# A change to a kernel

A Trainium2 kernel in raw Bass. Each change is traced through the code before it is run; then its result is given, and at the end why.

## The inputs

The reference program's inputs, by name, type and shape:

~~~text
L0_attn_hidden_states: float32 [2, 4096, 256]
L0_attn_Wq: float32 [256, 256]
L0_attn_Wk: float32 [256, 256]
L0_attn_Wv: float32 [256, 256]
L0_attn_Wo: float32 [256, 256]
L0_attn_norm_w: float32 [32]
L0_ffn_Wg: float32 [8, 256, 256]
L0_ffn_Wu: float32 [8, 256, 256]
L0_ffn_Wd: float32 [8, 256, 256]
L0_ffn_Wr: float32 [256, 8]
L0_ffn_temperature: float32 [1]
~~~

## The kernel

This version passes the check below. Parts that the changes do not touch are left out, as marked.

~~~python
import math
from contextlib import ExitStack
import concourse.bass as bass
from concourse import mybir
B, S, HID = 2, 4096, 256
H, D = 8, 32
E, INNER = 8, 256
P = 128
KT = HID // P
HG = H * D // P
HPG = H // HG
MT = INNER // P
ROWS = 256
BLOCKS = S // ROWS
# ... lines 15 to 21 stand in the diff
CENTER = 1.0 / math.e
LOWER = 0.5 - math.log(4.0 / 3.0)
UPPER = 0.5
TINY = 1e-8
# ... lines 26 to 48 stand in the diff
    [("ft", 0), ("ln2_add", 1), ("ln3_stats", 1)],
    [],
    [("ln3_apply", 1)],
    [("ft", 1)],
    [("ft_out", 0), ("ft_out", 1)],
    [],
]
# ... lines 56 to 76 stand in the diff
    [("ln2_apply", 1), ("ft", 0)],
    [("ln2_add", 1), ("ln3_stats", 1), ("ft_out", 0)],
    [("ln3_apply", 1)],
    [("ft", 1)],
    [("ft_out", 1)],
]
ROUTER = ("r",)
# ... lines 84 to 87 left out
N_PSUM = len(PSUM_STEPS)
def build_program(nc, x, wq_t, wkv_t, wo_t, norm_w, wg, wu, wd, wr, temperature, out):
    f32, f32r = mybir.dt.float32, mybir.dt.float32r
    ALU, ACT, AX = mybir.AluOpType, mybir.ActivationFunctionType, mybir.AxisListType
    ctx = ExitStack()
    with ctx:
        def sb(name, shape, dt=f32):
            return ctx.enter_context(nc.sbuf_tensor(name, shape, dt))
        def sem(name):
            return ctx.enter_context(nc.semaphore(name))
        w_hi = sb("w_hi", [P, 3 * E, 2, 256], f32r)
        w_lo = sb("w_lo", [P, 3 * E, 2, 256], f32r)
        wq_hi, wq_lo = sb("wq_hi", [P, KT, HID], f32r), sb("wq_lo", [P, KT, HID], f32r)
        wkv_hi, wkv_lo = sb("wkv_hi", [P, KT, 2 * HID], f32r), sb("wkv_lo", [P, KT, 2 * HID], f32r)
# ... lines 102 to 108 left out
        xs = sb("xs", [P, TILES, HID])
        rows = sb("rows", [P, TILES, HID])
        xt_hi, xt_lo = sb("xt_hi", [P, KT, TOK], f32r), sb("xt_lo", [P, KT, TOK], f32r)
        q_t = sb("q_t", [P, HG, TOK])
# ... lines 113 to 125 stand in the diff
        h_hi, h_lo = sb("h_hi", [P, 2, MT, TOK], f32r), sb("h_lo", [P, 2, MT, TOK], f32r)
        NSTAGE = 6
        late = sb("late", [P, NSTAGE * 512])
        h_f = late[:, 0:1024].rearrange("p (m n) -> p m n", m=MT)
# ... lines 130 to 134 left out
        rstd1, rstd2, rstd3, rstd4 = (sb(f"rstd{n}", [P, TILES]) for n in (1, 2, 3, 4))
        shift1, shift2, shift3, shift4 = (sb(f"shift{n}", [P, TILES]) for n in (1, 2, 3, 4))
# ... lines 137 to 144 stand in the diff
        rz = sb("rz", [P, TILES, 2, E])
        logit, tanh, inh = (sb(n, [P, TILES, E]) for n in ("logit", "tanh", "inh"))
# ... lines 147 to 161 stand in the diff
        out_stored = counter("out_stored", 32, 32)
        att_done = counter("att_done", N_PSUM)
        xn_ready = counter("xn_ready", 1)
        xt_hi_ready = counter("xt_hi_ready", KT)
        xt_ready = counter("xt_ready", KT)
        q_ready = counter("q_ready", HG)
# ... lines 168 to 174 stand in the diff
        rms_ready = counter("rms_ready", TILES)
        on_ready = counter("on_ready", TILES)
        su_read = counter("su_read", TILES)
        state_ready = counter("state_ready", TILES)
        ot_hi_ready = counter("ot_hi_ready", TILES)
        ot_ready = counter("ot_ready", TILES)
# ... lines 181 to 186 left out
        ft_hi_ready = counter("ft_hi_ready", 2)
# ... lines 188 to 192 left out
        tanh_ready = counter("tanh_ready", 1)
        dist_ready = counter("dist_ready", 1)
# ... lines 195 to 200 stand in the diff
        h_hi_ready = counter("h_hi_ready", 2 * E)
        h_lo_ready = counter("h_lo_ready", 2 * E)
        down_done = counter("down_done", 2 * E)
        down_read = counter("down_read", 2 * E)
        out_ready = counter("out_ready", 2)
        att_w_loaded = [sem(f"att_w_loaded{n}") for n in range(3)]
        small_loaded = sem("small_loaded")
        stage_loaded = [sem(f"stage_loaded{n}") for n in range(NSTAGE)]
        w_hi_ready = sem("w_hi_ready")
        w_ready = sem("w_ready")
        wo_scaled = sem("wo_scaled")
        wr_hi_ready = sem("wr_hi_ready")
# ... lines 213 to 218 stand in the diff
            base, offset = block
            value = offset * per_block + k + first
            if isinstance(base, int):
                if base * per_block + value > first:
                    eng.wait_ge(s, base * per_block + value)
            else:
                eng.wait_ge(s, base * per_block + value)
        READ_OUT = {ROUTER: (rz_copied, 1)}
        for n in range(KT):
            READ_OUT["xt", n] = (xt_ready, n + 1)
        for n in range(HG):
            READ_OUT["q", n] = (q_ready, n + 1)
# ... lines 231 to 238 stand in the diff
        for p in range(2):
            READ_OUT["wo", p] = (wo_copied, p + 1)
            READ_OUT["ft", p] = (ft_ready, p + 1)
        def psum_order(a):
# ... lines 243 to 250 stand in the diff
        def stage(u):
            n = (u + 4) % NSTAGE
            return n, late[:, 512 * n:512 * n + 512].rearrange("p (k n) -> p k n", k=2)
        wq_raw = late[:, 0:512].rearrange("p (k n) -> p k n", k=KT)
        wkv_raw = late[:, 512:1536].rearrange("p (k n) -> p k n", k=KT)
        wo_raw = late[:, 1536:2048].rearrange("p (k n) -> p k n", k=HG)
# ... lines 257 to 262 stand in the diff
            ts = slice(2 * p, 2 * p + 2)
            reach(eng, x1_copied, f, 1)
            reach(eng, fin_ready, f, p + 1)
            engine.tensor_tensor(x1_kept[:, ts, :], x1_kept[:, ts, :], fin[:, ts, :], ALU.add).then_inc(out_ready[0], 1)
        block_scope = ctx.enter_context(nc.Block())
        @block_scope.sync
        def _(sp):
# ... lines 270 to 277 left out
            sp.sem_inc(out_stored[0], out_stored[2])
# ... lines 279 to 300 left out
        def _(pe):
            def products(dst, pairs, before_low=None):
                terms = [(lhs, r_hi) for lhs_parts, (r_hi, _) in pairs for lhs in lhs_parts]
                low_terms = [(l_hi, r_lo) for (l_hi, _), (_, r_lo) in pairs]
                for n, (lhs, rhs) in enumerate(terms + low_terms):
                    if n == len(terms) and before_low:
                        before_low()
                    last = nc.tensor.matmul(dst, lhs, rhs, start=n == 0, stop=n == len(terms + low_terms) - 1)
                return last
# ... lines 310 to 316 stand in the diff
                else:
                    count, k = READ_OUT[PSUM_STEPS[N_PSUM - 2 + (number + N_PSUM) % 2]]
                    reach(pe, count, (a[0], a[1] - 1), k)
                if kind == "xt":
# ... lines 321 to 385 stand in the diff
                    p = step[1]
# ... lines 387 to 417 stand in the diff
            def attention(n, a):
                for step in STEPS[n]:
                    att_step(step, a)
            def first_expert(a, f):
                attention(0, a)
                for m in range(MT):
                    up(1, m, f)
                    if m > 0:
                        attention(2 * m, a)
# ... lines 427 to 444 stand in the diff
                up(0, 1, a)
                down(E - 1, 1, f)
            pe.wait_ge(const_ready, 1)
# ... lines 448 to 471 left out
        def _(act):
            def copy(dst, src):
                return nc.scalar.activation(dst, src, ACT.Copy)
            def ln_apply(n, k, a, dst, src, tiles, shift, rstd):
                reach(act, rstd_ready[n - 1], a, k)
                for t in tiles:
                    last = nc.scalar.activation(dst[:, t, :], src[:, t, :], ACT.Identity, bias=shift[:, t:t + 1],
                                                scale=rstd[:, t:t + 1])
                return last
            def normalise_x(a):
                ln_apply(1, 1, a, rows, xs, range(TILES), shift1, rstd1).then_inc(xn_ready[0], 1)
            def normalise_out(p, f):
                ln_apply(4, p + 1, f, fin, fin, range(2 * p, 2 * p + 2), shift4, rstd4).then_inc(fin_ready[0], 1)
            def att_step(step, a):
# ... lines 486 to 527 stand in the diff
                    ln_apply(2, p + 1, a, rows, rows, range(2 * p, 2 * p + 2), shift2, rstd2).then_inc(ln2_applied[0], 1)
                elif kind == "ln3_apply":
                    p = step[1]
# ... lines 531 to 537 stand in the diff
                reach(act, dist_ready, a, 0)
                nc.scalar.activation(tanh[:, :, :], logit[:, :, :], ACT.Tanh, scale=half_inv_t[:, 0:1])\
                    .then_inc(tanh_ready[0], 1)
            def keep_x1(f):
                reach(act, x1_ready, f, 2)
# ... lines 543 to 551 stand in the diff
                copy(h_hi[:, e % 2, m, :], h_f[:, m, :]).then_inc(h_hi_ready[0], 1)
            def attention(n, a, f=None):
                for step in STEPS[n]:
                    if step[0] == "keep_x1":
                        if f is not None:
                            keep_x1(f)
                    else:
                        att_step(step, a)
            def high_of_unit(u):
                n, raw = stage(u)
                act.wait_ge(stage_loaded[n], 16 * ((u // NSTAGE) + 1))
                copy(w_hi[:, u, :, :], raw).then_inc(w_hi_ready, 1)
            def first_expert(a, f, done):
# ... lines 565 to 574 left out
                silu(1, 1, f)
                if done is not None:
                    normalise_out(1, done)
                high(1, 1, f)
# ... lines 579 to 598 stand in the diff
                if more:
                    normalise_x((a[0], a[1] + 1))
                silu(0, 1, a)
# ... lines 602 to 604 left out
            copy(wq_hi[:, :, :], wq_raw).then_inc(w_hi_ready, 1)
            act.wait_ge(att_w_loaded[1], 16)
            copy(wkv_hi[:, :, :], wkv_raw).then_inc(w_hi_ready, 1)
            normalise_x((0, 0))
            act.wait_ge(wo_scaled, 1)
            copy(wo_hi[:, :, :], wo_raw).then_inc(w_hi_ready, 1)
# ... lines 611 to 613 left out
            nc.scalar.activation(wr_h0[:, :, E:2 * E], wr_raw[:, :, :], ACT.Copy, scale=0.0).then_inc(wr_hi_ready, 1)
# ... lines 615 to 643 left out
        def _(dve):
            def settle(ins):
                ins.then_inc(dve_own, 1)
                dve.wait_ge(dve_own, 1).then_inc(dve_own, -1)
            def low(dst, src, high_part):
                return nc.vector.tensor_tensor(dst, src, high_part.bitcast(f32), ALU.subtract)
            def ln_stats(n, src, tiles, bn, mv):
                for t in tiles:
                    last = nc.vector.bn_stats(bn[:, t, :], src[:, t, :])
                settle(last)
                for t in tiles:
                    last = nc.vector.bn_aggr(mv[:, t, :], bn[:, t, :])
                last.then_inc(moments_ready[n - 1][0], 1)
# ... lines 657 to 659 left out
            def att_step(step, a):
                kind = step[0]
# ... lines 662 to 684 stand in the diff
                    nc.vector.tensor_scalar(den2[:, :], o_sq[:, :, D], DENOM_EPS ** 2, RMS_EPS, ALU.max, ALU.mult)
                    settle(nc.vector.tensor_reduce(ssq[:, :], o_sq[:, :, 0:D], AX.X, ALU.add))
                    nc.vector.scalar_tensor_tensor(rms_in[:, :], ssq[:, :], 1.0 / D, den2[:, :], ALU.mult, ALU.add)\
                        .then_inc(rms_in_ready[0], 1)
                elif kind == "norm_apply":
# ... lines 690 to 693 left out
                    nc.vector.tensor_tensor(o_n[:, t % 2, :, :], o_sb[:, t % 2, :, 0:D],
                                            rms_f[:, t % 2, :].unsqueeze(2).broadcast_to([P, H, D]), ALU.mult)\
                        .then_inc(on_ready[0], 1)
# ... lines 697 to 704 stand in the diff
                    ln_stats(2, rows, range(2 * p, 2 * p + 2), bn2, mv2)
                elif kind == "ln2_add":
                    p = step[1]
                    ts = slice(2 * p, 2 * p + 2)
                    reach(dve, ln2_applied, a, p + 1)
                    reach(dve, x1_copied, a, 0)
                    nc.vector.tensor_tensor(x1[:, ts, :], rows[:, ts, :], xs[:, ts, :], ALU.add).then_inc(x1_ready[0], 1)
# ... lines 712 to 715 left out
                elif kind == "ft_out":
# ... lines 717 to 726 stand in the diff
                low(h_lo[:, e % 2, m, :], h_f[:, m, :], h_hi[:, e % 2, m, :]).then_inc(h_lo_ready[0], 1)
            def add_down(e, p, f):
                if e == 0:
# ... lines 730 to 736 stand in the diff
                        dst = fin if e == E - 1 else acc
                        last = nc.vector.scalar_tensor_tensor(dst[:, t, :], src, route[:, t, e:e + 1], acc[:, t, :],
                                                              ALU.mult, ALU.add)
                last.then_inc(down_read[0], 1)
# ... lines 741 to 743 left out
            def route_rank(a):
                shape = [P, TILES, E, E]
# ... lines 746 to 752 left out
                nc.vector.tensor_reduce(rank[:, :, :], nearer[:, :, :, :], AX.X, ALU.add).then_inc(rank_ready[0], 1)
# ... lines 754 to 771 left out
            def attention(n, a):
                for step in STEPS[n]:
                    att_step(step, a)
            LAG = 2
            def low_of_unit(u):
# ... lines 777 to 785 stand in the diff
            for g in range(HG):
                last = nc.vector.tensor_scalar(wo_raw[:, g, :], wo_raw[:, g, :], nw[:, g:g + 1], None, ALU.mult)
            last.then_inc(wo_scaled, 1)
            dve.wait_ge(w_hi_ready, 1)
            low(wq_lo[:, :, :], wq_raw, wq_hi[:, :, :]).then_inc(w_ready, 1)
            dve.wait_ge(w_hi_ready, 2)
            low(wkv_lo[:, :, :], wkv_raw, wkv_hi[:, :, :]).then_inc(w_ready, 1)
            dve.wait_ge(w_hi_ready, 3)
            low(wo_lo[:, :, :], wo_raw, wo_hi[:, :, :]).then_inc(w_ready, 1)
            dve.wait_ge(wr_hi_ready, 1)
            low(wr_hl[:, :, E:2 * E], wr_raw[:, :, :], wr_hl[:, :, 0:E]).then_inc(wr_ready, 1)
            settle(nc.vector.reciprocal(half_inv_t[:, :], temp[:, :]))
            nc.vector.tensor_scalar(half_inv_t[:, :], half_inv_t[:, :], 0.5, None, ALU.mult).then_inc(temp_ready, 1)
            dve.wait_ge(const_ready, 1)
            def first_expert(a, f, done):
# ... lines 801 to 803 left out
                low_hidden(1, 0, f)
                if done is not None:
                    out_stats(0, done)
                    out_stats(1, done)
                route_rank(f)
                route_weights(f)
                hidden(1, 1, f)
                low_hidden(1, 1, f)
                add_down(0, 0, f)
                add_down(0, 1, f)
# ... lines 814 to 836 stand in the diff
                    hidden(0, m, a)
                    low_hidden(0, m, a)
                    add_down(E - 1, m, f)
# ... lines 840 to 868 left out
        def _(pool):
            def settle(ins):
                ins.then_inc(pool_own, 1)
                pool.wait_ge(pool_own, 1).then_inc(pool_own, -1)
# ... lines 873 to 898 left out
            def router_logit(a):
                reach(pool, rz_copied, a, 1)
                nc.gpsimd.tensor_tensor(logit[:, :, :], rz[:, :, 0, :], rz[:, :, 1, :], ALU.add).then_inc(logit_ready[0], 1)
            def routing(a):
# ... lines 903 to 910 left out
                nc.gpsimd.tensor_tensor(dist[:, :, :], off[:, :, :], neg_off[:, :, :], ALU.add).then_inc(dist_ready[0], 1)
# ... lines 912 to 917 left out
            def attention(n, a):
                for step in STEPS[n]:
# ... lines 920 to 941 stand in the diff
                    att_step(step, (0, 0))
# ... lines 943 to 994 left out
~~~

## The check

Each version is built for the chip and then run in the instruction-level simulator with its race detector on. The run must end, and the outputs must be finite and agree with the reference within bounds. A version can fail by a data race, a semaphore race, a deadlock, NaN or inf, wrong values, a read of memory that it has not written, or a refusal by the build. The simulator fills memory that was never written with NaN and refuses most reads of bytes that still belong to an earlier tile.

## Change 1, to the kernel above

~~~diff
--- before.py
+++ after.py
@@ -15,7 +15,8 @@
 TILES = B * ROWS // P
 TOK = TILES * P
 VA = D + 1
-GV = HPG * VA
+C = 64
+PAIR = 2 * VA
 LN_EPS = 1e-5
 RMS_EPS = 1e-5
 DENOM_EPS = 1.0
@@ -26,23 +27,23 @@
 STEPS = [
     [("xt", 0), ("xt", 1)],
     [("kv", 0), ("q", 0)],
-    [("q", 1)],
-    [("kt", 0), ("kv", 1)],
-    [("s", 0, 0), ("s", 0, 1)],
-    [("kt", 1)],
-    [("o", 0), ("su", 0)],
-    [("s", 1, 0), ("s", 1, 1)],
-    [("kv", 2), ("keep_x1",), ("norm_stats", 0)],
-    [("kt", 2), ("o", 1), ("su", 1), ("norm_apply", 0)],
-    [("s", 2, 0), ("s", 2, 1)],
-    [("ot", 0), ("norm_stats", 1), ("kv", 3)],
-    [("kt", 3), ("o", 2), ("su", 2), ("norm_apply", 1)],
-    [("s", 3, 0), ("s", 3, 1)],
+    [("kv", 1), ("q", 1)],
+    [("kt", 0), ("su", 0)],
+    [("s", 0), ("kt", 1)],
+    [("su", 1)],
+    [("o", 0), ("s", 1)],
+    [("kv", 2), ("keep_x1",)],
+    [("kv", 3), ("norm_stats", 0)],
+    [("o", 1), ("kt", 2)],
+    [("su", 2), ("norm_apply", 0)],
+    [("s", 2), ("kt", 3), ("norm_stats", 1)],
+    [("ot", 0), ("su", 3)],
+    [("o", 2), ("s", 3), ("norm_apply", 1)],
     [("ot", 1), ("norm_stats", 2)],
-    [("o", 3), ("su", 3), ("norm_apply", 2), ("norm_stats", 3)],
-    [("wo", 0), ("ot", 2), ("norm_apply", 3)],
-    [("ln2_stats", 0)],
-    [("ln2_apply", 0), ("ot", 3)],
+    [("o", 3), ("norm_apply", 2)],
+    [("wo", 0), ("ot", 2), ("norm_stats", 3)],
+    [("norm_apply", 3), ("ln2_stats", 0)],
+    [("ot", 3), ("ln2_apply", 0)],
     [("ln2_add", 0), ("ln3_stats", 0)],
     [("wo", 1), ("ln3_apply", 0), ("ln2_stats", 1)],
     [("ln2_apply", 1)],
@@ -56,21 +57,21 @@
 FIRST_STEPS = [
     [("xt", 0), ("xt", 1)],
     [("kv", 0), ("q", 0)],
-    [("q", 1), ("kt", 0)],
-    [("kv", 1)],
-    [("s", 0, 0), ("s", 0, 1)],
-    [("kv", 2), ("kt", 1)],
-    [("o", 0), ("su", 0), ("norm_stats", 0)],
-    [("s", 1, 0), ("s", 1, 1)],
-    [("kv", 3), ("kt", 2), ("norm_apply", 0)],
-    [("o", 1), ("su", 1), ("norm_stats", 1)],
-    [("s", 2, 0), ("s", 2, 1)],
-    [("kt", 3), ("ot", 0), ("norm_apply", 1)],
-    [("o", 2), ("su", 2), ("norm_stats", 2)],
-    [("s", 3, 0), ("s", 3, 1)],
-    [("ot", 1), ("norm_apply", 2)],
-    [("o", 3), ("su", 3), ("norm_stats", 3)],
-    [("wo", 0), ("ot", 2)],
+    [("q", 1), ("kv", 1)],
+    [("kt", 0), ("su", 0)],
+    [("s", 0), ("kt", 1)],
+    [("kv", 2), ("su", 1)],
+    [("o", 0), ("s", 1)],
+    [("kv", 3), ("kt", 2), ("norm_stats", 0)],
+    [("o", 1)],
+    [("su", 2), ("norm_apply", 0)],
+    [("s", 2), ("kt", 3)],
+    [("norm_stats", 1)],
+    [("ot", 0), ("su", 3)],
+    [("o", 2), ("s", 3), ("norm_apply", 1)],
+    [("ot", 1), ("norm_stats", 2)],
+    [("o", 3), ("norm_apply", 2)],
+    [("wo", 0), ("ot", 2), ("norm_stats", 3)],
     [("norm_apply", 3), ("ln2_stats", 0), ("ot", 3), ("ln2_apply", 0)],
     [("wo", 1), ("ln2_add", 0), ("ln3_stats", 0)],
     [("ln2_stats", 1), ("ln3_apply", 0)],
@@ -113,13 +114,14 @@
         k_sb = sb("k_sb", [P, TILES, H * D])
         v_sb = sb("v_sb", [P, TILES, H, VA])
         kz = sb("kz", [P, HG, 2, P])
-        prob = sb("prob", [P, H, P])
-        fin = prob[:, :, :].rearrange("p (t a) n -> p t (a n)", t=TILES)
-        state = sb("state", [P, B, HG, GV])
-        state_add = sb("state_add", [P, HG, GV])
+        shared = sb("shared", [P, TILES * HID])
+        prob = shared[:, 0:H * C].rearrange("p (r n c) -> p r n c", r=2, c=C)
+        o_n = shared[:, H * C:H * C + 2 * H * D].rearrange("p (a h d) -> p a h d", a=2, h=H)
+        fin = shared[:, :].rearrange("p (t n) -> p t n", t=TILES)
+        state = sb("state", [P, B, 4, 2, HG * PAIR])
+        state_add = sb("state_add", [P, 2, 2, HG * PAIR])
         o_sb = sb("o_sb", [P, 2, H, VA])
         o_sq = sb("o_sq", [P, H, VA])
-        o_n = sb("o_n", [P, 2, H, D])
         ot_hi, ot_lo = (xt[:, 0, :].rearrange("p (a g n) -> p a g n", a=2, g=HG) for xt in (xt_hi, xt_lo))
         x1 = sb("x1", [P, TILES, HID])
         ft_hi, ft_lo = sb("ft_hi", [P, KT, TOK], f32r), sb("ft_lo", [P, KT, TOK], f32r)
@@ -137,8 +139,9 @@
         den2, ssq = sb("den2", [P, H]), sb("ssq", [P, H])
         rms_in, rms_f = sb("rms_in", [P, H]), sb("rms_f", [P, 2, H])
         ident = sb("ident", [P, P])
-        causal = sb("causal", [P, 1, P])
-        diag = sb("diag", [P, 1, HPG, VA])
+        causal = sb("causal", [P, 1, C])
+        pair_diag = sb("pair_diag", [P, 1, 2, HG * PAIR])
+        odd_even = sb("odd_even", [P, 2])
         before = sb("before", [P, 1, E, E])
         minus_half, minus_one = sb("minus_half", [P, H]), sb("minus_one", [P, TILES])
         euler = sb("euler", [P, TILES, E])
@@ -147,15 +150,16 @@
         off, neg_off, dist, zone, below = (sb(n, [P, TILES, E]) for n in ("off", "neg_off", "dist", "zone", "below"))
         expo, fallback, cube, rank = (sb(n, [P, TILES, E]) for n in ("expo", "fallback", "cube", "rank"))
         nearer, as_near = sb("nearer", [P, TILES, E, E]), sb("as_near", [P, TILES, E, E])
+        diag = as_near[:, :, :, :].rearrange("p t a b -> p (t a b)")[:, 0:HPG * VA].rearrange("p (j v) -> p j v", j=HPG)
         kinds = sb("kinds", [P, 2, TILES, E])
         sums, guarded, chosen = (sb(n, [P, 2, TILES]) for n in ("sums", "guarded", "chosen"))
         route = sb("route", [P, TILES, E])
         def bank(name):
             return ctx.enter_context(nc.psum_tensor(name, [P, 512], f32))
-        gate_ps = [bank(f"gate_ps{m}") for m in range(MT)]
+        gate_ps = bank("gate_ps")
         up_ps = [bank(f"up_ps{m}") for m in range(MT)]
-        down_ps = [bank(f"down_ps{p}") for p in range(2)]
-        att_ps = [bank(f"att_ps{n}") for n in range(2)]
+        down_ps = bank("down_ps")
+        att_ps = ctx.enter_context(nc.psum_tensor("att_ps", [P, 4, 512], f32))
         def counter(name, per_block, before_first=0):
             return sem(name), per_block, before_first
         x_loaded = counter("x_loaded", 32)
@@ -168,7 +172,7 @@
         k_ready = counter("k_ready", TILES)
         v_ready = counter("v_ready", TILES)
         kz_ready = counter("kz_ready", TILES)
-        prob_ready = counter("prob_ready", TILES * HG)
+        prob_ready = counter("prob_ready", TILES)
         o_copied = counter("o_copied", TILES)
         o_squared = counter("o_squared", TILES)
         rms_in_ready = counter("rms_in_ready", TILES)
@@ -195,6 +199,7 @@
         fallback_ready = counter("fallback_ready", 1)
         rank_ready = counter("rank_ready", 1)
         route_ready = counter("route_ready", 1)
+        gate_done = counter("gate_done", 2 * E)
         up_done = counter("up_done", 2 * E)
         silu_ready = counter("silu_ready", 2 * E)
         h_ready = counter("h_ready", 2 * E)
@@ -213,6 +218,7 @@
         wr_ready = sem("wr_ready")
         temp_ready = sem("temp_ready")
         const_ready = sem("const_ready")
+        quarters_begun = sem("quarters_begun")
         dve_own, pool_own = sem("dve_own"), sem("pool_own")
         def reach(eng, count, block, k):
             s, per_block, first = count
@@ -231,8 +237,7 @@
         for t in range(TILES):
             READ_OUT["kv", t] = (v_ready, t + 1)
             READ_OUT["kt", t] = (kz_ready, t + 1)
-            for g in range(HG):
-                READ_OUT["s", t, g] = (prob_ready, HG * t + g + 1)
+            READ_OUT["s", t] = (prob_ready, t + 1)
             READ_OUT["o", t] = (o_copied, t + 1)
             READ_OUT["su", t] = (su_read, t + 1)
             READ_OUT["ot", t] = (ot_ready, t + 1)
@@ -243,8 +248,9 @@
             return FIRST_PSUM_STEPS if isinstance(a[0], int) and a[0] + a[1] == 0 else PSUM_STEPS
         def number_of(step, a):
             return psum_order(a).index(step)
-        def att_bank(step, a):
-            return att_ps[number_of(step, a) % 2]
+        def att_half(step, a):
+            n = number_of(step, a) % 2
+            return att_ps[:, 2 * n:2 * n + 2, 0:256]
         UNITS = 3 * E
         def unit_src(u):
             return (wg, wu, wd)[u % 3][u // 3, :, :].rearrange("(k p) n -> p k n", p=P)
@@ -257,6 +263,10 @@
         ATT_W = 3
         def rows_of(dram, b, row):
             return dram[b, bass.ds(row, ROWS), :].rearrange("(c p) n -> p c n", p=P)
+        def halves(ap):
+            return ap.rearrange("p (a n) -> p a n", a=2)
+        def by_chunk(ap):
+            return ap.rearrange("p g (i c) -> p i g c", i=2)
         def tiles_of(tensor, b):
             return tensor[:, b:TILES:B, :]
         def out_add(engine, eng, p, f):
@@ -310,7 +320,7 @@
             def att_step(step, a):
                 if step not in PSUM_STEPS:
                     return
-                kind, dst, number = step[0], att_bank(step, a), number_of(step, a)
+                kind, dst, number = step[0], att_half(step, a), number_of(step, a)
                 if number >= 2:
                     count, k = READ_OUT[psum_order(a)[number - 2]]
                     reach(pe, count, a, k)
@@ -321,65 +331,81 @@
                     k = step[1]
                     reach(pe, xn_ready, a, 1)
                     for t in range(TILES):
-                        last = nc.tensor.transpose(dst[:, t * P:t * P + P], rows[:, t, k * P:k * P + P], ident[:, :])
+                        last = nc.tensor.transpose(dst[:, t // 2, t % 2 * P:t % 2 * P + P], rows[:, t, k * P:k * P + P],
+                                                   ident[:, :])
                 elif kind == "q":
                     g = step[1]
                     reach(pe, xt_ready, a, KT)
-                    last = products(dst[:, :], [((wq_hi[:, k, g * P:g * P + P], wq_lo[:, k, g * P:g * P + P]),
-                                                 (xt_hi[:, k, :], xt_lo[:, k, :])) for k in range(KT)])
+                    for n in range(2):
+                        c = slice(256 * n, 256 * n + 256)
+                        last = products(dst[:, n, :], [((wq_hi[:, k, g * P:g * P + P], wq_lo[:, k, g * P:g * P + P]),
+                                                        (xt_hi[:, k, c], xt_lo[:, k, c])) for k in range(KT)])
                 elif kind == "kv":
                     t = slice(step[1] * P, step[1] * P + P)
                     reach(pe, xt_ready, a, KT)
-                    last = products(dst[:, :], [((xt_hi[:, k, t], xt_lo[:, k, t]), (wkv_hi[:, k, :], wkv_lo[:, k, :]))
-                                                for k in range(KT)])
+                    for n in range(2):
+                        c = slice(256 * n, 256 * n + 256)
+                        last = products(dst[:, n, :], [((xt_hi[:, k, t], xt_lo[:, k, t]), (wkv_hi[:, k, c], wkv_lo[:, k, c]))
+                                                       for k in range(KT)])
                 elif kind == "kt":
                     t = step[1]
                     reach(pe, k_ready, a, t + 1)
                     for g in range(HG):
-                        last = nc.tensor.transpose(dst[:, g * P:g * P + P], k_sb[:, t, g * P:g * P + P], ident[:, :])
+                        last = nc.tensor.transpose(dst[:, g, 0:P], k_sb[:, t, g * P:g * P + P], ident[:, :])
                 elif kind == "s":
-                    t, half = step[1:]
-                    if half == 0:
-                        return
+                    t = step[1]
                     reach(pe, q_ready, a, HG)
                     reach(pe, kz_ready, a, t + 1)
+                    pe.sem_inc(quarters_begun, 1)
+                    for n in range(2 * HG):
+                        g, j = divmod(n, 2)
+                        for i in range(2):
+                            for r in range(2):
+                                half = slice(64 * r, 64 * r + 64)
+                                tok = t * P + C * i
+                                last = nc.tensor.matmul(dst[C * i:C * i + C, r, C * n:C * n + C],
+                                                        kz[half, g, j, C * i:C * i + C], q_t[half, g, tok:tok + C],
+                                                        start=True, stop=True)
+                elif kind == "o":
+                    t = step[1]
+                    reach(pe, prob_ready, a, t + 1)
+                    reach(pe, v_ready, a, t + 1)
+                    reach(pe, state_ready, a, t + 1)
+                    for i in range(2):
+                        for g in range(HG):
+                            tok = t * P + C * i
+                            nc.tensor.matmul(dst[C * g:C * g + C, i, 0:HPG * VA], q_t[:, g, tok:tok + C],
+                                             state[:, t % B, t // B * 2 + i, :, g * PAIR:g * PAIR + PAIR],
+                                             start=True, stop=False)
+                    for j in range(HPG):
+                        for g in range(HG):
+                            for i in range(2):
+                                chunk = slice(C * i, C * i + C)
+                                last = nc.tensor.matmul(dst[C * g:C * g + C, i, j * VA:j * VA + VA],
+                                                        prob[chunk, j // 2, 2 * g + j % 2, :], v_sb[chunk, t, g * HPG + j, :],
+                                                        start=False, stop=j == HPG - 1)
+                elif kind == "su":
+                    t = step[1]
+                    reach(pe, v_ready, a, t + 1)
+                    pe.sem_inc(quarters_begun, 1)
                     for g in range(HG):
-                        for j in range(2):
-                            for r in range(2):
-                                rows64 = slice(64 * r, 64 * r + 64)
-                                n = g * 2 + j
-                                last = nc.tensor.matmul(att_bank(("s", t, r), a)[:, n * P:n * P + P], kz[rows64, g, j, :],
-                                                        q_t[rows64, g, t * P:t * P + P], start=True, stop=True)
-                                if r == 0 and n == 3:
-                                    last.then_inc(att_done[0], 1)
-                elif kind == "o":
-                    t = step[1]
-                    reach(pe, prob_ready, a, HG * t + HG)
-                    reach(pe, v_ready, a, t + 1)
-                    reach(pe, state_ready, a, t - B + 1)
-                    for g in range(HG):
-                        nc.tensor.matmul(dst[:, g * GV:g * GV + GV], q_t[:, g, t * P:t * P + P], state[:, t % B, g, :],
-                                         start=True, stop=False)
-                        for j in range(HPG):
-                            h = g * HPG + j
-                            last = nc.tensor.matmul(dst[:, h * VA:h * VA + VA], prob[:, h, :], v_sb[:, t, h, :],
-                                                    start=False, stop=j == HPG - 1)
-                elif kind == "su":
-                    t = step[1]
-                    for g in range(HG):
-                        last = nc.tensor.matmul(dst[:, g * GV:g * GV + GV], k_sb[:, t, g * P:g * P + P],
-                                                v_sb[:, t, g * HPG:g * HPG + HPG, :], start=True, stop=True)
+                        for x in range(2):
+                            for i in range(2):
+                                chunk, c = slice(C * i, C * i + C), g * P + 64 * x
+                                h = g * HPG + 2 * x
+                                last = nc.tensor.matmul(dst[64 * x:64 * x + 64, i, g * PAIR:g * PAIR + PAIR],
+                                                        k_sb[chunk, t, c:c + 64], v_sb[chunk, t, h:h + 2, :],
+                                                        start=True, stop=True)
                 elif kind == "ot":
                     t = step[1]
                     reach(pe, on_ready, a, t + 1)
-                    for g in range(HG):
-                        last = nc.tensor.transpose(dst[:, g * P:g * P + P], o_n[:, t % 2, g * HPG:g * HPG + HPG, :],
-                                                   ident[:, :])
+                    for i in range(2):
+                        last = nc.tensor.transpose(dst[:, i, 0:P], o_n[:, t % 2, i * HPG:i * HPG + HPG, :], ident[:, :])
                 elif kind == "wo":
                     p = step[1]
                     reach(pe, ot_ready, a, 2 * p + 2)
                     for t in range(2):
-                        last = products(dst[:, t * HID:t * HID + HID],
+                        last = products(dst[:, t, :],
                                         [((ot_hi[:, t, g, :], ot_lo[:, t, g, :]), (wo_hi[:, g, :], wo_lo[:, g, :]))
                                          for g in range(HG)])
                 elif kind == "ft":
@@ -387,31 +413,32 @@
                     reach(pe, x1n_ready, a, p + 1)
                     for k in range(KT):
                         for t in range(2):
-                            c = (2 * k + t) * P
-                            last = nc.tensor.transpose(dst[:, c:c + P], rows[:, 2 * p + t, k * P:k * P + P], ident[:, :])
+                            last = nc.tensor.transpose(dst[:, k, t * P:t * P + P], rows[:, 2 * p + t, k * P:k * P + P], ident[:, :])
                 elif kind == "r":
                     reach(pe, ft_ready, a, 2)
                     for t in range(TILES):
-                        cols, ts = dst[:, t * 2 * E:(t + 1) * 2 * E], slice(t * P, t * P + P)
+                        cols, ts = dst[:, 0, t * 2 * E:(t + 1) * 2 * E], slice(t * P, t * P + P)
                         for k in range(KT):
                             nc.tensor.matmul(cols, ft_hi[:, k, ts], wr_hl[:, k, :], start=k == 0, stop=False)
                             last = nc.tensor.matmul(cols, ft_lo[:, k, ts], wr_h0[:, k, :], start=False, stop=k == KT - 1)
                 last.then_inc(att_done[0], 1)
             def up(e, m, f):
-                reach(pe, ft_hi_ready, f, 2)
-                reach(pe, h_ready, f, 2 * e + m - 1)
                 c = slice(m * P, m * P + P)
-                for n, dst in ((0, gate_ps[m]), (1, up_ps[m])):
-                    last = products(dst[:, :], [((w_hi[:, 3 * e + n, k, c], w_lo[:, 3 * e + n, k, c]),
+                def into(dst, n):
+                    return products(dst[:, :], [((w_hi[:, 3 * e + n, k, c], w_lo[:, 3 * e + n, k, c]),
                                                  (ft_hi[:, k, :], ft_lo[:, k, :])) for k in range(KT)],
                                     before_low=lambda: reach(pe, ft_ready, f, 2))
-                last.then_inc(up_done[0], 1)
+                reach(pe, ft_hi_ready, f, 2)
+                reach(pe, silu_ready, f, 2 * e + m)
+                into(gate_ps, 0).then_inc(gate_done[0], 1)
+                reach(pe, h_ready, f, 2 * e + m - 1)
+                into(up_ps[m], 1).then_inc(up_done[0], 1)
             def down(e, p, f):
                 reach(pe, h_lo_ready, f, 2 * e + 2)
-                reach(pe, down_read, f, 2 * e + p - 1)
+                reach(pe, down_read, f, 2 * e + p)
                 for t in range(2):
                     c = slice((2 * p + t) * P, (2 * p + t) * P + P)
-                    last = products(down_ps[p][:, t * HID:t * HID + HID],
+                    last = products(down_ps[:, t * HID:t * HID + HID],
                                     [((h_hi[:, e % 2, m, c], h_lo[:, e % 2, m, c]),
                                       (w_hi[:, 3 * e + 2, m, :], w_lo[:, 3 * e + 2, m, :])) for m in range(MT)])
                 last.then_inc(down_done[0], 1)
@@ -427,18 +454,12 @@
                     down(0, m, f)
                     attention(2 * m + 1, a)
             def rest(a, f):
-                for e in range(2, E - 1):
+                for e in range(2, E):
                     for m in range(MT):
                         up(e, m, f)
                         attention(4 * e - 4 + 2 * m, a)
                         down(e - 1, m, f)
                         attention(4 * e - 3 + 2 * m, a)
-                up(E - 1, 0, f)
-                up(E - 1, 1, f)
-                down(E - 2, 0, f)
-                for n in range(4 * E - 8, 4 * E - 4):
-                    attention(n, a)
-                down(E - 2, 1, f)
                 up(0, 0, a)
                 att_step(ROUTER, a)
                 down(E - 1, 0, f)
@@ -486,42 +507,41 @@
                 kind = step[0]
                 if step in PSUM_STEPS and kind not in ("s", "su", "ft"):
                     reach(act, att_done, a, number_of(step, a) + 1)
-                    src = att_bank(step, a)
+                    src = att_half(step, a)
                 if kind == "xt":
-                    copy(xt_hi[:, step[1], :], src[:, :]).then_inc(xt_hi_ready[0], 1)
+                    copy(halves(xt_hi[:, step[1], :]), src).then_inc(xt_hi_ready[0], 1)
                 elif kind == "q":
-                    copy(q_t[:, step[1], :], src[:, :]).then_inc(q_ready[0], 1)
+                    copy(halves(q_t[:, step[1], :]), src).then_inc(q_ready[0], 1)
                 elif kind == "kv":
                     t = step[1]
-                    copy(k_sb[:, t, :], src[:, 0:HID]).then_inc(k_ready[0], 1)
-                    copy(v_sb[:, t, :, 0:D], src[:, HID:2 * HID].rearrange("p (h d) -> p h d", h=H))\
+                    copy(k_sb[:, t, :], src[:, 0, :]).then_inc(k_ready[0], 1)
+                    copy(v_sb[:, t, :, 0:D], src[:, 1, :].rearrange("p (h d) -> p h d", h=H))\
                         .then_inc(v_ready[0], 1)
                 elif kind == "kt":
-                    for j in range(HPG):
-                        r = slice(j * D, j * D + D)
-                        last = copy(kz[r, :, j % 2, :], src[r, 0:HG * P].rearrange("p (g s) -> p g s", g=HG))
+                    for j in range(2):
+                        last = nc.scalar.activation(kz[:, :, j, :], src[:, :, 0:P], ACT.Copy, scale=odd_even[:, j:j + 1])
                     last.then_inc(kz_ready[0], 1)
                 elif kind == "o":
                     t = step[1]
                     reach(act, on_ready, a, t - 1)
-                    copy(o_sb[:, t % 2, :, :], src[:, 0:H * VA].rearrange("p (h v) -> p h v", h=H))\
+                    copy(o_sb[:, t % 2, :, :].rearrange("p (i j) v -> p i (j v)", i=2), src[:, :, 0:HPG * VA])\
                         .then_inc(o_copied[0], 1)
                     reach(act, rms_in_ready, a, t)
                     reach(act, o_copied, a, t + 1)
                     nc.scalar.activation(o_sq[:, :, :], o_sb[:, t % 2, :, :], ACT.Square).then_inc(o_squared[0], 1)
                 elif kind == "ot":
                     t = step[1]
-                    copy(ot_hi[:, t % 2, :, :], src[:, 0:HG * P].rearrange("p (g n) -> p g n", g=HG))\
+                    copy(by_chunk(ot_hi[:, t % 2, :, :]), src[:, :, 0:P].rearrange("p i (g c) -> p i g c", g=HG))\
                         .then_inc(ot_hi_ready[0], 1)
                 elif kind == "wo":
                     p = step[1]
-                    copy(rows[:, 2 * p:2 * p + 2, :], src[:, :].rearrange("p (t n) -> p t n", t=2))\
+                    copy(rows[:, 2 * p:2 * p + 2, :], src)\
                         .then_inc(wo_copied[0], 1)
                 elif kind == "ft_out":
                     p = step[1]
                     reach(act, att_done, a, number_of(("ft", p), a) + 1)
                     reach(act, up_done, a, 0)
-                    copy(ft_hi[:, :, p * 2 * P:(p + 1) * 2 * P], att_bank(("ft", p), a)[:, :].rearrange("p (k n) -> p k n", k=KT))\
+                    copy(ft_hi[:, :, p * 2 * P:(p + 1) * 2 * P], att_half(("ft", p), a))\
                         .then_inc(ft_hi_ready[0], 1)
                 elif kind == "ln2_apply":
                     p = step[1]
@@ -531,7 +551,7 @@
                     ln_apply(3, p + 1, a, rows, x1, range(2 * p, 2 * p + 2), shift3, rstd3).then_inc(x1n_ready[0], 1)
                 elif kind == "r":
                     reach(act, logit_ready, a, 0)
-                    copy(rz[:, :, :, :], src[:, 0:TILES * 2 * E].rearrange("p (t a e) -> p t a e", t=TILES, a=2))\
+                    copy(rz[:, :, :, :], src[:, 0, 0:TILES * 2 * E].rearrange("p (t a e) -> p t a e", t=TILES, a=2))\
                         .then_inc(rz_copied[0], 1)
             def router_tanh(a):
                 reach(act, logit_ready, a, 1)
@@ -543,9 +563,9 @@
                 reach(act, out_stored, f, 0)
                 copy(x1_kept[:, :, :], x1[:, :, :]).then_inc(x1_copied[0], 1)
             def silu(e, m, f):
-                reach(act, up_done, f, 2 * e + m + 1)
+                reach(act, gate_done, f, 2 * e + m + 1)
                 reach(act, h_lo_ready, f, 2 * e + m - 1)
-                nc.scalar.activation(h_f[:, m, :], gate_ps[m][:, :], ACT.Silu).then_inc(silu_ready[0], 1)
+                nc.scalar.activation(h_f[:, m, :], gate_ps[:, :], ACT.Silu).then_inc(silu_ready[0], 1)
             def high(e, m, f):
                 reach(act, h_ready, f, 2 * e + m + 1)
                 reach(act, down_done, f, 2 * e - 2)
@@ -579,20 +599,12 @@
                 if a is not None:
                     attention(3, a, f)
             def rest(a, f, more=True):
-                for e in range(2, E - 1):
+                for e in range(2, E):
                     for m in range(MT):
                         silu(e, m, f)
                         attention(4 * e - 4 + 2 * m, a, f)
                         high(e, m, f)
                         attention(4 * e - 3 + 2 * m, a, f)
-                silu(E - 1, 0, f)
-                high(E - 1, 0, f)
-                attention(4 * E - 8, a, f)
-                attention(4 * E - 7, a, f)
-                silu(E - 1, 1, f)
-                attention(4 * E - 6, a, f)
-                high(E - 1, 1, f)
-                attention(4 * E - 5, a, f)
                 silu(0, 0, a)
                 att_step(ROUTER, a)
                 high(0, 0, a)
@@ -662,23 +674,26 @@
                 if kind == "xt":
                     k = step[1]
                     reach(dve, xt_hi_ready, a, k + 1)
-                    low(xt_lo[:, k, :], att_bank(step, a)[:, :], xt_hi[:, k, :]).then_inc(xt_ready[0], 1)
+                    low(halves(xt_lo[:, k, :]), att_half(step, a), halves(xt_hi[:, k, :])).then_inc(xt_ready[0], 1)
                 elif kind == "s":
-                    t, r = step[1:]
+                    t = step[1]
                     reach(dve, att_done, a, number_of(step, a) + 1)
-                    nc.vector.tensor_tensor(prob[:, :, :].rearrange("p (g x) n -> p g x n", g=HG)[:, :, 2 * r:2 * r + 2, :],
-                                            att_bank(step, a)[:, :].rearrange("p (g x n) -> p g x n", g=HG, x=2),
-                                            causal[:, :, :].unsqueeze(1).broadcast_to([P, HG, 2, P]), ALU.mult)\
+                    nc.vector.tensor_tensor(prob[:, :, :, :], att_half(step, a).rearrange("p r (n c) -> p r n c", c=C),
+                                            causal[:, :, :].unsqueeze(1).broadcast_to([P, 2, 2 * HG, C]), ALU.mult)\
                         .then_inc(prob_ready[0], 1)
                 elif kind == "su":
                     t = step[1]
+                    b, n = t % B, t // B * 2
                     reach(dve, att_done, a, number_of(step, a) + 1)
-                    nc.vector.tensor_tensor(state_add[:, :, :], att_bank(step, a)[:, 0:HG * GV].rearrange("p (g v) -> p g v", g=HG),
-                                            diag[:, :, :, :].rearrange("p a j v -> p a (j v)").broadcast_to([P, HG, GV]),
-                                            ALU.mult).then_inc(su_read[0], 1)
+                    shape = [P, 2, 2, HG * PAIR]
+                    nc.vector.tensor_tensor(state_add[:, :, :, :],
+                                            att_half(step, a)[:, :, 0:HG * PAIR].unsqueeze(2).broadcast_to(shape),
+                                            pair_diag[:, :, :, :].broadcast_to(shape), ALU.mult).then_inc(su_read[0], 1)
                     reach(dve, su_read, a, t + 1)
-                    nc.vector.tensor_tensor(state[:, t % B, :, :], state[:, t % B, :, :], state_add[:, :, :], ALU.add)\
-                        .then_inc(state_ready[0], 1)
+                    settle(nc.vector.tensor_tensor(state[:, b, n + 1, :, :], state[:, b, n, :, :], state_add[:, 0, :, :],
+                                                   ALU.add))
+                    nc.vector.tensor_tensor(state[:, b, (n + 2) % 4, :, :], state[:, b, n + 1, :, :], state_add[:, 1, :, :],
+                                            ALU.add).then_inc(state_ready[0], 1)
                 elif kind == "norm_stats":
                     t = step[1]
                     reach(dve, o_squared, a, t + 1)
@@ -697,8 +712,8 @@
                 elif kind == "ot":
                     t = step[1]
                     reach(dve, ot_hi_ready, a, t + 1)
-                    low(ot_lo[:, t % 2, :, :], att_bank(step, a)[:, 0:HG * P].rearrange("p (g n) -> p g n", g=HG),
-                        ot_hi[:, t % 2, :, :]).then_inc(ot_ready[0], 1)
+                    low(by_chunk(ot_lo[:, t % 2, :, :]), att_half(step, a)[:, :, 0:P].rearrange("p i (g c) -> p i g c", g=HG),
+                        by_chunk(ot_hi[:, t % 2, :, :])).then_inc(ot_ready[0], 1)
                 elif kind == "ln2_stats":
                     p = step[1]
                     reach(dve, wo_copied, a, p + 1)
@@ -717,10 +732,11 @@
                     p = step[1]
                     c = slice(p * 2 * P, (p + 1) * 2 * P)
                     reach(dve, ft_hi_ready, a, p + 1)
-                    low(ft_lo[:, :, c], att_bank(("ft", p), a)[:, :].rearrange("p (k n) -> p k n", k=KT), ft_hi[:, :, c])\
+                    low(ft_lo[:, :, c], att_half(("ft", p), a), ft_hi[:, :, c])\
                         .then_inc(ft_ready[0], 1)
             def hidden(e, m, f):
                 reach(dve, silu_ready, f, 2 * e + m + 1)
+                reach(dve, up_done, f, 2 * e + m + 1)
                 nc.vector.tensor_tensor(h_f[:, m, :], h_f[:, m, :], up_ps[m][:, :], ALU.mult).then_inc(h_ready[0], 1)
             def low_hidden(e, m, f):
                 reach(dve, h_hi_ready, f, 2 * e + m + 1)
@@ -730,7 +746,7 @@
                     reach(dve, route_ready, f, 1)
                 reach(dve, down_done, f, 2 * e + p + 1)
                 for n in range(2):
-                    t, src = 2 * p + n, down_ps[p][:, n * HID:(n + 1) * HID]
+                    t, src = 2 * p + n, down_ps[:, n * HID:(n + 1) * HID]
                     if e == 0:
                         last = nc.vector.tensor_scalar(acc[:, t, :], src, route[:, t, e:e + 1], None, ALU.mult)
                     else:
@@ -777,9 +793,7 @@
                 dve.wait_ge(w_hi_ready, ATT_W + u + 1)
                 low(w_lo[:, u, :, :], stage(u)[1], w_hi[:, u, :, :]).then_inc(w_ready, 1)
             x_stats((0, 0))
-            for j in range(2):
-                nc.vector.memset(kz[:, :, j, :], 0.0)
-            nc.vector.memset(state[:, :, :, :], 0.0)
+            nc.vector.memset(state[:, :, 0, :, :], 0.0)
             settle(nc.vector.memset(v_sb[:, :, :, D:VA], 1.0))
             dve.wait_ge(small_loaded, 48)
             dve.wait_ge(att_w_loaded[2], 16)
@@ -814,23 +828,13 @@
                 if done is not None:
                     reach(dve, out_ready, done, 2)
             def rest(a, f, more=True):
-                for e in range(2, E - 1):
+                for e in range(2, E):
                     for m in range(MT):
                         hidden(e, m, f)
                         attention(4 * e - 4 + 2 * m, a)
                         low_hidden(e, m, f)
                         add_down(e - 1, m, f)
                         attention(4 * e - 3 + 2 * m, a)
-                hidden(E - 1, 0, f)
-                low_hidden(E - 1, 0, f)
-                attention(4 * E - 8, a)
-                attention(4 * E - 7, a)
-                hidden(E - 1, 1, f)
-                attention(4 * E - 6, a)
-                low_hidden(E - 1, 1, f)
-                attention(4 * E - 5, a)
-                add_down(E - 2, 0, f)
-                add_down(E - 2, 1, f)
                 if more:
                     x_stats((a[0], a[1] + 1))
                 for m in range(MT):
@@ -920,22 +924,27 @@
                     att_step(step, a)
             nc.gpsimd.memset(ident[:, :], 0.0)
             nc.gpsimd.memset(causal[:, :, :], 1.0)
-            nc.gpsimd.memset(diag[:, :, :, :], 1.0)
+            nc.gpsimd.memset(diag[:, :, :], 1.0)
             nc.gpsimd.memset(before[:, :, :, :], 1.0)
             nc.gpsimd.memset(minus_half[:, :], -0.5)
             nc.gpsimd.memset(minus_one[:, :], -1.0)
             settle(nc.gpsimd.memset(euler[:, :, :], math.e))
             nc.gpsimd.affine_select(out=ident[:, :], in_=ident[:, :], compare_op=ALU.not_equal, fill=1.0,
                                     base=0, pattern=[[-1, P]], channel_multiplier=1)
-            nc.gpsimd.affine_select(out=causal[:, 0, :], in_=causal[:, 0, :], compare_op=ALU.is_ge, fill=0.0,
-                                    base=0, pattern=[[1, P]], channel_multiplier=-1)
+            settle(nc.gpsimd.affine_select(out=causal[:, 0, :], in_=causal[:, 0, :], compare_op=ALU.is_ge, fill=0.0,
+                                           base=C, pattern=[[1, C]], channel_multiplier=-1))
+            nc.gpsimd.affine_select(out=causal[0:C, 0, :], in_=causal[0:C, 0, :], compare_op=ALU.is_ge, fill=0.0,
+                                    base=0, pattern=[[1, C]], channel_multiplier=-1)
             nc.gpsimd.affine_select(out=before[:, 0, :, :], in_=before[:, 0, :, :], compare_op=ALU.is_ge, fill=0.0,
                                     base=-1, pattern=[[1, E], [-1, E]], channel_multiplier=0)
-            settle(nc.gpsimd.affine_select(out=diag[:, 0, :, :], in_=diag[:, 0, :, :], compare_op=ALU.is_ge, fill=0.0,
+            settle(nc.gpsimd.affine_select(out=diag[:, :, :], in_=diag[:, :, :], compare_op=ALU.is_ge, fill=0.0,
                                            base=0, pattern=[[-D, HPG], [0, VA]], channel_multiplier=1))
-            nc.gpsimd.affine_select(out=diag[:, 0, :, :], in_=diag[:, 0, :, :], compare_op=ALU.is_ge, fill=0.0,
-                                    base=D - 1, pattern=[[D, HPG], [0, VA]], channel_multiplier=-1)\
-                .then_inc(const_ready, 1)
+            settle(nc.gpsimd.affine_select(out=diag[:, :, :], in_=diag[:, :, :], compare_op=ALU.is_ge, fill=0.0,
+                                           base=D - 1, pattern=[[D, HPG], [0, VA]], channel_multiplier=-1))
+            for g in range(HG):
+                nc.gpsimd.tensor_copy(pair_diag[:, 0, :, g * PAIR:g * PAIR + PAIR],
+                                      diag[:, :, :].rearrange("p (x j) v -> p x (j v)", x=2))
+            nc.gpsimd.tensor_tensor(odd_even[:, :], diag[:, 0:2, 0], diag[:, 2:4, 0], ALU.add).then_inc(const_ready, 1)
             x_root((0, 0))
             for steps in FIRST_STEPS:
                 for step in steps:
~~~

### Trace

1. The diff, in order.
- `C = 64` and `PAIR = 66` replace `GV`.
- STEPS and FIRST_STEPS are reordered. `("s", t)` loses its half, and `("su", t)` moves ahead of `("o", t)`; in STEPS `("su", 0)` now sits at index 3.
- SBUF: `shared` holds `prob`, `o_n` and `fin`. `state` becomes [P, B, 4, 2, 132] and `state_add` [P, 2, 2, 132]. `causal` is narrower, `pair_diag` and `odd_even` are new, and `diag` lies in `as_near`.
- PSUM: one `gate_ps`, two `up_ps`, one `down_ps`, four banks of `att_ps`.
- Semaphores: `prob_ready` counts TILES, `gate_done` and `quarters_begun` are new.
- PE: every att step uses `att_half`; `s`, `o`, `su` run in 64-row parts. `up` and `down` have new waits. `rest` runs e to E-1 uniformly.
- ACT, DVE: matching reads, a scaled `kt` copy, two-stage state. The `kz` memset goes and the `state` memset now covers only slot 0.
- Pool: new constants.

2. PSUM space: 1 + 2 + 1 + 4 = 8 banks, exactly what exists. Each `dst[:, n, :]` has 256 fp32 inside one bank.

3. SBUF grows: `state` +6336, `state_add` +1056, `pair_diag` +1056, `o_n` -2048, `diag` -528, `causal` -256, about 5.6 KB in all. The large tensors (weights 98304, wq/wkv/wo 16384, xs/rows/x1/q/k 20480, v 4224, xt/ft 16384, h 16384, late 12288, `acc` and `x1_kept` 8192 if they do not lie in `late`, and the rest) plus small ones come to at most roughly 220 KB after the change and 214 KB before. The earlier figure exceeds about 208 KiB although that version builds, so the estimate is likely too high. Some declarations are left out, so a little doubt stays.

4. Is `kz` written before PE reads it? `kt` writes `kz[:, :, j, :]` over all 128 partitions for j = 0, 1. `odd_even[:, 0]` = diag head 0 + head 2, which is 1 on partitions 0-31 and 64-95; column 1 is 1 on the others. Row half r with j gives head 2r + j. The bytes are complete without the memset. `odd_even` precedes `const_ready`, PE waits for that, and ACT waits for PE.

5. Numbers in `s` and `o`. `s` puts head g, 2r + j at bank r, column 64(2g + j), keys of chunk i on partitions 64i. `o` reads `prob[chunk, j // 2, 2 * g + j % 2, :]`, the same place. Row tile r writes bank r in `s`; row tile i writes bank i in `su` and `o`. The PSUM page's rule against different row tiles in one bank is respected. In `o`, `start=True` covers quadrants 64g of bank i once, and the later matmuls accumulate into those bits. The causal mask: base C leaves partitions below 64 alone, and the second select handles them.

6. State slots. For t = 0, slot 1 = slot 0 + add 0 and slot 2 = slot 1 + add 1. For t = 2, slots 3 and 0 are written. `o` reads slots n and n + 1 after `state_ready` t + 1. `su` 2 overwrites slot 0 only after its `att_done`, which follows `o` 0 on PE. Only slot 0 needs the memset. The mask agrees with layout x, j, v.

7. `shared`: `fin` of the finished block must be read before `prob` is written. DVE's `reach(dve, out_ready, done, 2)` stands before `rest`, and `s` 0 is STEPS[4], in `rest`. That closes the aliasing for both `prob` and `o_n`. `quarters_begun` has no printed wait and climbs to 128; nothing printed depends on it.

8. Prologue with FIRST_STEPS. PE: kt 0, su 0, s 0, kt 1. DVE: su 0, s 0. ACT's `o` 1 waits for `rms_in_ready` 1, given by norm_stats 0 at index 7, ahead of `o` 1 at 8. `o` 2 needs on_ready 1 (index 9) and norm_stats 1 (index 11). No cycle. The last PSUM number is 32 if the left-out lines filter as before, so the parity of the wrap-around wait still matches.

9. Steady state, `first_expert`, on PE: attention(0), up(1,0), down(0,0), attention(1), up(1,1), attention(2), down(0,1), attention(3). attention(3) is now kt 0 and `su` 0. Before the change it was kt 0 and kv 1, for which DVE has no branch, and steps 1 and 2 had none either. Now DVE must serve `su` 0. Where does it?

10. DVE's `first_expert` is printed from line 804: low_hidden(1,0), out_stats, route_rank, route_weights, hidden(1,1), low_hidden(1,1), add_down(0,0), add_down(0,1), then the `out_ready` wait, then `def rest`, whose first att call is attention(4). No attention call stands in lines 804 to 815. Only lines 801 to 803 of this function are left out, so any call for step 3 lies there, ahead of low_hidden(1,0).

11. Case one: DVE calls attention(3) in lines 801-803. It waits in `reach(dve, att_done, a, number_of(step, a) + 1)` for `su` 0. PE issues `su` 0 after down(0,1). That down now waits `reach(pe, down_read, f, 2 * e + p)` = 1, the increment of add_down(0,0). DVE reaches add_down(0,0) only after the call it is stuck in. It is a cycle. The old wait was 2e + p - 1 = 0 and would not have closed it.

12. Case two: DVE calls only attention(0) there, enough for the old order. Then `su` 0 of block 1 is never read. PE's order is kt 0, su 0, s 0, kt 1, and kt 1 waits for READ_OUT of the step two before, `su_read` at 4 + 1 = 5. DVE serves s 0, then hits low_hidden and add_down, then attention(5) with `su` 1, waiting for an `att_done` that lies beyond kt 1 on PE. `su_read` stays at 4. Both stop.

13. Could a call sit in lines 840-868, between `first_expert` and `rest`? The printed lines do not show it, and with the old STEPS it would have done nothing. It is the one escape.

14. The uniform `rest`. PE: up(e,0), attention, down(e-1,0), attention, up(e,1), attention, down(e-1,1). DVE's add_down(e-1,0) precedes hidden(e,1), so the single `down_ps` frees in time. `up` waits for silu_ready 2e + m before reusing `gate_ps`, and `hidden` now waits for `up_done`. This part is sound.

15. Weighing. Layout, masks, PSUM rows and aliasing hold. The fault met first is DVE's missing or misplaced service of `("su", 0)` in the first steady iteration, together with the tightened `down_read` wait. Either reading of the three unseen lines leads to PE and DVE waiting for each other. The forecast is a deadlock; the remaining doubt is an unseen call between `first_expert` and `rest`.

Verdict before the run: it deadlocks (chance of passing: 14 in 100).

### Result

The version deadlocked.

~~~text
DeadlockException: Deadlock detected!
simulate(): machine quiescent with 8 timeline(s) still parked — deadlock:
  Core 0: DVE waits for ACT, ACT waits for PE, PE waits for DVE.
  The program has branches, so an instruction said to be still to come may never run.
  Core 0: DVE is stuck at I-3996 (TensorTensor, kernel.py:661): h_hi_ready (Sem147) is 4 and must be >= 5. ACT I-3158 (Activation, kernel.py:495) would add 1, but comes 3 instructions after I-3152, where ACT is stuck; 43 more instructions would add to it.
  Core 0: ACT is stuck at I-3152 (Activation, kernel.py:522): att_done (Sem102) is 42 and must be >= 43. PE I-804 (Matmult, kernel.py:366) adds 1 on each pass of its loop, and PE is stuck in that loop at I-807; 57 more instructions would add to it.
  Core 0: PE is stuck at I-807 (RegisterAlu, just before kernel.py:354): su_read (Sem116) is 4 and must be >= 5. DVE I-4005 (TensorTensor, kernel.py:689) would add 1, but comes 5 instructions after I-3996, where DVE is stuck; 5 more instructions would add to it.
  Core 0: SP is stuck at I-5071 (FusedRegOps, just before kernel.py:282): x1_ready (Sem121) is 2 and must be >= 4. DVE I-4174 (TensorTensor, kernel.py:726) would add 1, but comes 105 instructions after I-3996, where DVE is stuck; 3 more instructions would add to it.
  Core 0: PL is stuck at I-4851 (RegisterAlu, just before kernel.py:901): rms_in_ready (Sem113) is 4 and must be >= 5. DVE I-4041 (TensorScalar
~~~

## Trying a fix

Step 12 found it: `su_read` at 4 of 5 on PE, `att_done` 42 of 43 (`kt` 1) on ACT, and `h_hi_ready` 4 of 5 on DVE, in `low_hidden(2, 0, f)`. DVE must call `attention(3, a)` after `add_down(0, 0, f)`, which avoids step 11's cycle.

~~~diff
--- before.py
+++ after.py
@@ -826,4 +826,6 @@
                 add_down(0, 0, f)
                 add_down(0, 1, f)
+                if a is not None:
+                    attention(3, a)
                 if done is not None:
                     reach(dve, out_ready, done, 2)
~~~

After `add_down(0, 1, f)` nothing that PE needs before `su` 0 remains with DVE, so `su_read` reaches 5 and `kt` 1 can start. `su` touches `state` and `state_add`, not `shared`, so it may precede the `out_ready` wait. The guard mirrors ACT's. The printed order of later steps shows no cycle. The risk is the left-out tail, where the single `down_ps` tightens the waits, and values not yet compared. Chance of passing: 80 in 100.

The patched version passed the check.

The run confirms that serving `su` 0 at this place ends the deadlock and that the outputs agree; the patched version was not run on a chip. It cures the fault and takes back no line of the change. The guard was not tested alone, so its need is not proven. By the printed order the call could also stand between `add_down(0, 0, f)` and `add_down(0, 1, f)`, or, as far as the left-out calls of `out_add` allow, after the `out_ready` wait; neither place was run.

## Why change 1 failed

The deciding rule is in the code: each engine must serve, once for every block, each step for which it has a branch. Here that matters because PE reuses half of `att_ps` only after READ_OUT of the step two before.

Before the change nothing was lost: the old index 3 held only `("kt", 0), ("kv", 1)`, for which DVE has no branch, so the missing `attention(3, a)` in its `first_expert` did no harm.

These are real semaphore waits, so a chip would hang too.

The trace in hindsight. Step 12 decided it, building on steps 9 and 10.

Step 12 is wrong on DVE's stopping place: "then hits low_hidden and add_down, then attention(5)". DVE stops inside that `low_hidden`, because ACT's wait for `kt` 1 precedes `high(2, 0, f)`. ACT is missing from its cycle.

Step 15 blames "the tightened `down_read` wait"; it takes no part in this deadlock, since `add_down(0, 0, f)` ran before the stop. It does decide where the cure may stand.

Steps 11 to 13 rested on left-out lines. The result rules out the call supposed in step 11 and the escape in step 13. Step 3's "214 KB before" is an estimate made without the left-out declarations; the build's acceptance settles the space doubt.

To carry over. When a step table shared by several engines is reordered, check for each engine that every index now holding work for it is actually called for every block, at a place where its waits close no cycle, especially indices that were empty for that engine before.
